# A change to a kernel

A Trainium2 kernel in Tile for eight cores. Each change is traced through the code before it is run; then its result is given, and at the end why.

## The inputs

From the reference program:

~~~python
kernel_name = 'mk_perceiver_d1_seqx_r8_e53472'
~~~

The reference program's inputs, by name, type and shape, before any split over the cores:

~~~text
x: bfloat16 [32, 64, 128]
ctx_1024: bfloat16 [32, 1601, 128]
L0_xattn_Wq: bfloat16 [128, 128]
L0_xattn_bq: bfloat16 [128]
L0_xattn_Wk: bfloat16 [128, 128]
L0_xattn_bk: bfloat16 [128]
L0_xattn_Wv: bfloat16 [128, 128]
L0_xattn_bv: bfloat16 [128]
L0_xattn_Wo: bfloat16 [128, 128]
L0_attn_w_qkv: bfloat16 [128, 384]
L0_attn_b_qkv: bfloat16 [384]
L0_attn_a_q: bfloat16 [8, 16]
L0_attn_b_q: bfloat16 [16, 8]
L0_attn_a_v: bfloat16 [8, 16]
L0_attn_b_v: bfloat16 [16, 8]
L0_attn_w_proj: bfloat16 [128, 128]
L0_attn_b_proj: bfloat16 [128]
L0_ffn_gate_w: bfloat16 [8, 128]
L0_ffn_w1: bfloat16 [8, 512, 128]
L0_ffn_w2: bfloat16 [8, 128, 512]
L0_ffn_w3: bfloat16 [8, 512, 128]
~~~

## The kernel

This version passes the check below.

~~~python
import concourse.bass as bass
from concourse import mybir
from concourse.kernels.custom_comms.mesh import tile_mesh_allgather_device
F32 = mybir.dt.float32
BF = mybir.dt.bfloat16
AF = mybir.ActivationFunctionType
ALU = mybir.AluOpType
AX = mybir.AxisListType
B, N, E, H, M = 4, 64, 128, 16, 1601
SCALE = 8 ** -0.5
SHIFT = -60.0
KAPQ, KAPK = 6.5, 8.0
SHARD = ("core_a", "core_b", "hbm")
def input_shard_spec():
    return {"x": (SHARD, None, None), "ctx_1024": (SHARD, None, None)}
def bc(ap, axis, n):
    return ap.unsqueeze(axis).broadcast_to([*ap.shape[:axis], n, *ap.shape[axis:]])
class K:
    def __init__(self, tc, ins, outs):
        self.tc, self.nc, self.ins, self.outs = tc, tc.nc, ins, outs
        self.uid = 0
    def sb(self, shape, dt, name, tag=None, bufs=None):
        kw = {}
        if bufs:
            kw["bufs"] = bufs
        return self.pool.tile(shape, dt, name=name, tag=tag or name, **kw)
    def pkv(self, shape, dt=F32):
        return self.psk.tile(shape, dt, name="pk", tag="pk")
    def pm(self, shape, dt=F32, g=0):
        if g:
            return self.pss.tile(shape, dt, name="s", tag="s")
        return self.psm.tile(shape, dt, name="pm", tag="pm")
    def load(self):
        nc, ins = self.nc, self.ins
        nc.scalar.preload_act_table_set("exp_and_others")
        self.ctxT = [self.sb([128, M], BF, f"ctxT{b}") for b in range(B)]
        self.xin = self.sb([128, 2, E], BF, "xin")
        self.wnat = self.sb([128, 4, E], BF, "wnat")
        self.rows = self.sb([16, E], BF, "rows")
        self.wqkv = self.sb([128, 384], BF, "wqkv")
        self.wproj = self.sb([128, E], BF, "wproj")
        self.bproj = self.sb([1, E], BF, "bproj")
        self.w1T = self.sb([128, 4096], BF, "w1T")
        self.w3T = self.sb([128, 4096], BF, "w3T")
        self.w2T = self.sb([128, 4, 1024], BF, "w2T")
        def ctx(b, lo, hi):
            nc.sync.dma_start_transpose(out=self.ctxT[b][:, lo:hi], in_=ins["ctx_1024"][b][lo:hi, :])
        def wl(q, i, k):
            q.dma_start(out=self.wnat[:, i, :], in_=ins["L0_xattn_" + k][:, :])
        nc.scalar.dma_start(out=self.xin[:], in_=ins["x"].rearrange("(g b) n d -> (b n) g d", b=2))
        ctx(0, 0, 512)
        wl(nc.scalar, 0, "Wk")
        wl(nc.scalar, 1, "Wq")
        wl(nc.scalar, 2, "Wv")
        ctx(0, 512, 1600)
        g = nc.gpsimd
        self.consts0()
        g.dma_start(out=self.rows[0:4, :], in_=ins["ctx_1024"][:, 1600, :])
        row = lambda n, lo, hi, at: g.dma_start(out=self.rows[at : at + (hi - lo) // 128, :], in_=ins[n][lo:hi].rearrange("(o d) -> o d", d=128))
        row("L0_xattn_bq", 0, 128, 4)
        self.consts1()
        row("L0_xattn_bv", 0, 128, 5)
        row("L0_attn_b_qkv", 0, 128, 6)
        row("L0_attn_b_qkv", 256, 384, 7)
        g.dma_start(out=self.rows[8:16, :], in_=ins["L0_ffn_gate_w"][:, :])
        wl(g, 3, "Wo")
        g.dma_start(out=self.wqkv[:], in_=ins["L0_attn_w_qkv"][:, :])
        g.dma_start(out=self.wproj[:], in_=ins["L0_attn_w_proj"][:, :])
        g.dma_start(out=self.bproj[:], in_=ins["L0_attn_b_proj"].rearrange("(o d) -> o d", o=1))
        self.lora = {}
        for k in ("q", "v"):
            a = self.sb([8, 16], BF, "la" + k)
            b_ = self.sb([16, 8], BF, "lb" + k)
            g.dma_start(out=a[:], in_=ins["L0_attn_a_" + k][:, :])
            g.dma_start(out=b_[:], in_=ins["L0_attn_b_" + k][:, :])
            self.lora[k] = (a, b_)
        for b in range(1, B):
            ctx(b, 0, 1600)
        nc.sync.dma_start_transpose(out=self.w1T[:], in_=ins["L0_ffn_w1"].rearrange("e h d -> (e h) d"))
        nc.sync.dma_start_transpose(out=self.w3T[:], in_=ins["L0_ffn_w3"].rearrange("e h d -> (e h) d"))
        nc.sync.dma_start_transpose(out=self.w2T[:], in_=ins["L0_ffn_w2"].rearrange("e d h -> (e d) h"))
    def consts0(self):
        g = self.nc.gpsimd
        self.half = self.sb([128, 1], F32, "half")
        g.memset(self.half[:], -0.5)
        self.ident = self.sb([128, 128], BF, "ident")
        g.memset(self.ident[:], 0.0)
        g.affine_select(out=self.ident[:], in_=self.ident[:], pattern=[[-1, 128]], base=0, channel_multiplier=1, compare_op=ALU.not_equal, fill=1.0)
        m16 = self.sb([128, 16], BF, "m16")
        g.memset(m16[:], 1.0)
        g.affine_select(out=m16[:], in_=m16[:], pattern=[[-8, 16]], base=0, channel_multiplier=1, compare_op=ALU.is_ge, fill=0.0)
        g.affine_select(out=m16[:], in_=m16[:], pattern=[[8, 16]], base=7, channel_multiplier=-1, compare_op=ALU.is_ge, fill=0.0)
        self.m16 = m16
    def consts1(self):
        g = self.nc.gpsimd
        self.ones = self.sb([1, 128], BF, "ones")
        g.memset(self.ones[:], 1.0)
        self.vaug = [self.sb([128, 13, 8, 17], BF, f"vaug{b}") for b in range(B)]
        for b in range(B):
            g.memset(self.vaug[b][:, :, :, 16:17], 1.0)
        self.v2aug = [self.sb([128, 8, 17], BF, f"v2aug{b}") for b in range(2)]
        for b in range(2):
            g.memset(self.v2aug[b][:, :, 16:17], 1.0)
    def masks(self):
        nc = self.nc
        m16 = self.m16
        self.par = self.sb([128, 2], F32, "par")
        nc.vector.tensor_reduce(out=self.par[:], in_=m16[:].rearrange("p (a b) -> p b a", b=2), axis=AX.X, op=ALU.add)
    def prep_w(self, i):
        nc = self.nc
        ps = self.pm([128, E], BF)
        nc.tensor.transpose(ps[:], self.wnat[:, i, :], self.ident[:])
        nc.vector.tensor_copy(self.wT[:, i, :], ps[:])
    def prep_rows(self):
        nc = self.nc
        ps = self.pm([128, 16], BF)
        nc.tensor.transpose(ps[:], self.rows[:], self.ident[0:16, 0:16])
        self.cols = self.sb([128, 16], BF, "cols")
        nc.vector.tensor_copy(self.cols[:], ps[:])
        self.gateT = self.cols[:, 8:16]
        self.biasf = self.sb([128, 4], F32, "biasf")
        nc.vector.tensor_copy(self.biasf[:], self.cols[:, 4:8])
        for b in range(B):
            nc.vector.tensor_copy(self.ctxT[b][:, 1600:1601], self.cols[:, b : b + 1])
    def prep2(self):
        nc = self.nc
        self.prep_w(3)
        yield
        self.wo2 = self.sb([128, 2, E], BF, "wo2")
        self.wp2 = self.sb([128, 2, E], BF, "wp2")
        for hh in range(2):
            nc.vector.tensor_scalar(out=self.wo2[:, hh, :], in0=self.wT[:, 3, :], scalar1=self.par[:, hh : hh + 1], scalar2=None, op0=ALU.mult)
            nc.vector.tensor_scalar(out=self.wp2[:, hh, :], in0=self.wproj[:], scalar1=self.par[:, hh : hh + 1], scalar2=None, op0=ALU.mult)
        yield
        i8 = self.ident[0:8, 0:8]
        r8 = self.sb([8, 16, 8], BF, "r8")
        nc.vector.tensor_copy(r8[:], bc(i8, 1, 16))
        self.wqv = self.sb([128, 2, E], BF, "wqv")
        self.bqv = self.sb([128, 2], BF, "bqv")
        self.bqf = self.sb([128, 2], F32, "bqf")
        for i, k in enumerate(("q", "v")):
            a, b_ = self.lora[k]
            bt = self.sb([16, 16, 8], BF, "bt" + k)
            nc.vector.tensor_copy(bt[:], bc(b_[:], 1, 16))
            yield
            ps = self.pm([16, 128])
            nc.tensor.matmul(ps[:], a[:], r8[:].rearrange("p a b -> p (a b)"), start=True, stop=True)
            aT = self.sb([16, 128], BF, "aT" + k)
            nc.vector.tensor_scalar(out=aT[:], in0=ps[:], scalar1=2.0, scalar2=None, op0=ALU.mult)
            yield
            ps2 = self.pm([128, 128])
            nc.tensor.matmul(ps2[:], aT[:], bt[:].rearrange("p a b -> p (a b)"), start=True, stop=True)
            m = self.sb([128, 16, 8], F32, "bdf" + k)
            nc.vector.tensor_tensor(out=m[:], in0=ps2[:].rearrange("p (a b) -> p a b", b=8), in1=bc(self.m16[:], 2, 8), op=ALU.mult)
            mb = self.sb([128, 128], BF, "bdm" + k)
            nc.vector.tensor_add(mb[:], m[:].rearrange("p a b -> p (a b)"), self.ident[:])
            wsl = self.wqkv[:, 0:128] if k == "q" else self.wqkv[:, 256:384]
            yield
            ps3 = self.pm([128, 128], BF)
            nc.tensor.transpose(ps3[:], wsl, self.ident[:])
            wt = self.sb([128, 128], BF, "wt" + k)
            nc.vector.tensor_copy(wt[:], ps3[:])
            yield
            ps4 = self.pm([128, 130])
            nc.tensor.matmul(ps4[:, 0:128], wt[:], mb[:], start=True, stop=True)
            nc.tensor.matmul(ps4[:, 128:129], mb[:], self.cols[:, 6 + i : 7 + i], start=True, stop=True)
            nc.vector.tensor_copy(self.wqv[:, i, :], ps4[:, 0:128])
            nc.vector.tensor_copy(self.bqv[:, i : i + 1], ps4[:, 128:129])
            nc.vector.tensor_copy(self.bqf[:, i : i + 1], ps4[:, 128:129])
            yield
        ps = self.pm([128, 2, E])
        nc.tensor.matmul(ps[:, 0, :], self.cols[:, 5:6].broadcast_to([128, 128]), self.wT[:, 3, :], start=True, stop=True)
        nc.tensor.matmul(ps[:, 1, :], self.bqv[:, 1:2].broadcast_to([128, 128]), self.wproj[:], start=True, stop=False)
        nc.tensor.matmul(ps[:, 1, :], self.ones[:], self.bproj[:], start=False, stop=True)
        self.crow = self.sb([128, 2, E], F32, "crow")
        nc.vector.tensor_copy(self.crow[:], ps[:])
        self.xc = self.sb([128, 2, E], F32, "xc")
        nc.gpsimd.tensor_tensor(self.xc[:], self.xin[:], bc(self.crow[:, 0, :], 1, 2), ALU.add)
        yield
    def layernorm(self, x, tag, g=0):
        nc = self.nc
        st = self.sb([128, 6], F32, "st" + tag, bufs=2)
        mv = self.sb([128, 2], F32, "mv" + tag, bufs=2)
        nc.vector.bn_stats(st[:], x)
        nc.vector.bn_aggr(mv[:], st[:])
        ve = self.sb([128, 1], F32, "ve" + tag, bufs=2)
        nc.vector.tensor_scalar(out=ve[:], in0=mv[:, 1:2], scalar1=1e-5, scalar2=None, op0=ALU.add)
        rs = self.sb([128, 1], F32, "rs" + tag, bufs=2)
        nc.gpsimd.tensor_tensor(rs[:], ve[:], self.half[:], ALU.pow)
        yield
        xn = self.sb([128, E], BF, "xn" + tag, bufs=2)
        nc.vector.tensor_scalar(out=xn[:], in0=x, scalar1=mv[:, 0:1], scalar2=rs[:, 0:1], op0=ALU.subtract, op1=ALU.mult)
        yield
        ps = self.pm([128, 128], BF, g)
        nc.tensor.transpose(ps[:], xn[:], self.ident[:])
        t = self.sb([128, 128], BF, "tp" + tag, bufs=2)
        nc.vector.tensor_copy(t[:], ps[:])
        yield
        return t
    def make_bd(self, qps, bias, tag, engines):
        nc = self.nc
        qc = self.sb([128, 128], BF, "qc" + tag, bufs=2)
        nc.vector.tensor_scalar(out=qc[:], in0=qps, scalar1=bias, scalar2=KAPQ, op0=ALU.add, op1=ALU.min)
        nc.vector.tensor_scalar(out=qc[:], in0=qc[:], scalar1=-KAPQ, scalar2=None, op0=ALU.max)
        out = []
        for bp, eng in enumerate(engines):
            bd = self.sb([128, 16, 64], BF, f"bd{tag}{bp}", bufs=2)
            q = qc[:, bp * 64 : bp * 64 + 64]
            for h0 in (0, 8):
                self.last_pool = eng.tensor_tensor(out=bd[:, h0 : h0 + 8], in0=bc(q, 1, 8), in1=bc(self.m16[:, h0 : h0 + 8], 2, 64), op=ALU.mult)
            out.append(bd)
        yield
        return out
    def q_pair(self, g):
        nc = self.nc
        xnT = yield from self.layernorm(self.xin[:, g, :], "a")
        ps = self.pm([128, 128])
        nc.tensor.matmul(ps[:], self.wT[:, 1, :], xnT[:], start=True, stop=True)
        self.bds[g] = yield from self.make_bd(ps[:], self.biasf[:, 0:1], "a", (nc.gpsimd if g else nc.vector, nc.gpsimd))
    def kv(self, b):
        nc = self.nc
        kt = self.kt[b] = self.sb([128, M], BF, f"kt{b}")
        for c0 in range(0, 13, 4):
            lo, hi = c0 * 128, min(M, c0 * 128 + 512)
            ps = self.pkv([128, 512])
            nc.tensor.matmul(ps[:, : hi - lo], self.wT[:, 0, :], self.ctxT[b][:, lo:hi], start=True, stop=True)
            nc.vector.tensor_scalar(out=kt[:, lo:hi], in0=ps[:, : hi - lo], scalar1=KAPK, scalar2=-KAPK, op0=ALU.min, op1=ALU.max)
            yield
            ps = self.pkv([128, 4, 8, 16])
            nch = min(4, 13 - c0)
            for j in range(nch):
                k0, k1 = (c0 + j) * 128, min(M, (c0 + j) * 128 + 128)
                nc.tensor.matmul(ps[: k1 - k0, j].rearrange("p a b -> p (a b)"), self.ctxT[b][:, k0:k1], self.wT[:, 2, :], start=True, stop=True)
            kp = 128 if nch == 4 else 65
            nc.vector.tensor_copy(self.vaug[b][:kp, c0 : c0 + nch, :, 0:16], ps[:kp, :nch])
            yield
    def scores(self, b, c):
        nc = self.nc
        k0, k1 = c * 128, min(M, c * 128 + 128)
        kp = k1 - k0
        bdf = self.bds[b // 2][b % 2][:].rearrange("p a n -> p (a n)")
        s = self.pss.tile([128, 1024], F32, name="s", tag="s")
        for i in range(2):
            nc.tensor.matmul(s[:kp, i * 512 : i * 512 + 512], self.kt[b][:, k0:k1], bdf[:, i * 512 : i * 512 + 512], start=True, stop=True)
        return s, kp
    def exp(self, s, kp):
        p = self.sb([128, 1024], BF, "p", bufs=6)
        self.nc.scalar.activation(p[:kp, :], s[:kp, :], AF.Exp, scale=SCALE, bias=SHIFT)
        return p
    def av(self, b, c, kp, p):
        if c == 0:
            self.po[b] = self.pso.tile([128, 8, 17], F32, name="po", tag="po")
        po = self.po[b]
        for hp in range(8):
            self.nc.tensor.matmul(po[:, hp, :], p[:kp, hp * 128 : hp * 128 + 128], self.vaug[b][:kp, c, hp, :], start=(c == 0 and hp == 0), stop=(c == 12 and hp == 7), skip_group_check=True)
    def normalise1(self, po, tag):
        nc = self.nc
        rd = self.sb([128, 8], F32, "rd" + tag, bufs=2)
        nc.vector.reciprocal(rd[:], po[:, :, 16])
        on = self.sb([128, 8, 16], BF, "on" + tag, bufs=2)
        nc.vector.tensor_tensor(out=on[:], in0=po[:, :, 0:16], in1=bc(rd[:], 2, 16), op=ALU.mult)
        return on
    def normalise2(self, on, tag, g=0):
        nc = self.nc
        ps = self.pkv([128, 128], BF) if tag == "x" else self.pm([128, 128], BF, g)
        nc.tensor.transpose(ps[:], on[:].rearrange("p a b -> p (a b)"), self.ident[:])
        t = self.sb([128, 128], BF, "ot" + tag, bufs=2)
        nc.vector.tensor_copy(t[:], ps[:])
        return t
    def project(self, ots, w2, g):
        nc = self.nc
        ps = self.pm([128, 128], F32, g)
        for bp in range(2):
            for hh in range(2):
                nc.tensor.matmul(ps[64 * bp : 64 * bp + 64, :], ots[bp][:, hh * 64 : hh * 64 + 64], w2[:, hh, :], start=(hh == 0), stop=(hh == 1))
        return ps
    def tail(self, g):
        nc = self.nc
        ps = self.project([self.ots[2 * g], self.ots[2 * g + 1]], self.wo2, g)
        x1 = self.sb([128, E], F32, "x1", bufs=2)
        nc.vector.tensor_add(x1[:], ps[:], self.xc[:, g, :])
        xnT = yield from self.layernorm(x1[:], "b", g)
        x1c = self.sb([128, E], F32, "x1c", bufs=2)
        nc.gpsimd.tensor_tensor(x1c[:], x1[:], self.crow[:, 1, :], ALU.add)
        ps = self.pm([128, 3, 128], F32, g)
        nc.tensor.matmul(ps[:, 0, :], self.wqv[:, 0, :], xnT[:], start=True, stop=True)
        nc.tensor.matmul(ps[:, 1, :], self.wqkv[:, 128:256], xnT[:], start=True, stop=True)
        nc.tensor.matmul(ps[:, 2, :], xnT[:], self.wqv[:, 1, :], start=True, stop=True)
        kc = self.sb([128, 128], BF, "kc", bufs=2)
        nc.vector.tensor_scalar(out=kc[:], in0=ps[:, 1, :], scalar1=KAPK, scalar2=-KAPK, op0=ALU.min, op1=ALU.max)
        bd = yield from self.make_bd(ps[:, 0, :], self.bqf[:, 0:1], "b", (nc.gpsimd, nc.gpsimd) if g == 0 else (nc.vector, nc.vector))
        if g == 0:
            self.hold = self.last_pool.ins
        va = self.v2aug[g]
        nc.vector.tensor_copy(va[:, :, 0:16], ps[:, 2, :].rearrange("p (a b) -> p a b", b=16))
        yield
        p = self.sb([128, 1024], BF, "p2", bufs=2)
        s = [self.pm([128, 512], F32, g) for i in range(2)]
        for i in range(2):
            for bp in range(2):
                nc.tensor.matmul(s[i][64 * bp : 64 * bp + 64, :], kc[:, bp * 64 : bp * 64 + 64], bd[bp][:, 8 * i : 8 * i + 8].rearrange("p a n -> p (a n)"), start=True, stop=True)
        for i in range(2):
            nc.scalar.activation(p[:, i * 512 : i * 512 + 512], s[i][:], AF.Exp, scale=SCALE, bias=SHIFT)
        if g:
            nc.scalar.preload_act_table_set("silu_and_others")
        yield
        ons = []
        for bp in range(2):
            po = self.pm([128, 8, 17], F32, g)
            for hp in range(8):
                nc.tensor.matmul(po[:, hp, :], p[64 * bp : 64 * bp + 64, hp * 128 : hp * 128 + 128], va[64 * bp : 64 * bp + 64, hp, :], start=(hp == 0), stop=(hp == 7), skip_group_check=True)
            ons.append(self.normalise1(po, "b"))
            yield
        ots = []
        for bp in range(2):
            ots.append(self.normalise2(ons[bp], "b", g))
        yield
        ps = self.project(ots, self.wp2, g)
        x2 = self.sb([128, E], F32, "x2", bufs=2)
        nc.vector.tensor_add(x2[:], ps[:], x1c[:])
        xT = yield from self.layernorm(x2[:], "c", g)
        ps = self.pm([128, 8], F32, g)
        nc.tensor.matmul(ps[:], xT[:], self.gateT, start=True, stop=True)
        sc = self.sb([128, 8], F32, "sc", bufs=2)
        nc.vector.tensor_copy(sc[:], ps[:])
        top = self.sb([128, 8], F32, "top", bufs=2)
        nc.vector.max(top[:], sc[:])
        mid = self.sb([128, 1], F32, "mid", bufs=2)
        nc.vector.tensor_scalar(out=mid[:], in0=top[:, 0:1], scalar1=top[:, 1:2], scalar2=-0.5, op0=ALU.add, op1=ALU.mult)
        yield
        ex = self.sb([128, 8], F32, "ex", bufs=2)
        nc.scalar.activation(ex[:], sc[:], AF.Tanh, bias=mid[:, 0:1])
        em = self.sb([128, 8], F32, "em", bufs=2)
        nc.vector.tensor_scalar(out=em[:], in0=sc[:], scalar1=top[:, 1:2], scalar2=(0.25 if g == 0 else 0.5), op0=ALU.is_ge, op1=ALU.mult)
        yield
        cw = self.sb([128, 8], F32, "cw", bufs=2)
        nc.vector.scalar_tensor_tensor(out=cw[:], in0=ex[:], scalar=1.0, in1=em[:], op0=ALU.add, op1=ALU.mult)
        self.moe_in[g] = (x2, xT, cw)
        yield
    def moe_down(self, g, e, hs):
        nc = self.nc
        py = self.pkv([128, 128])
        for c in range(4):
            nc.tensor.matmul(py[:], hs[c], self.w2T[:, c, e * 128 : e * 128 + 128], start=(c == 0), stop=(c == 3))
        x2, _, cw = self.moe_in[g]
        src = x2 if e == 0 else self.acc[g]
        dst = self.sb([128, E], F32, "acc", bufs=4) if e < 7 else None
        nc.vector.scalar_tensor_tensor(out=(dst[:] if dst else self.res[:, g, :]), in0=py[:], scalar=cw[:, e : e + 1], in1=src[:], op0=ALU.mult, op1=ALU.add)
        self.acc[g] = dst
    def up(self, g, e, cs, dst):
        for w, t in zip((self.w1T, self.w3T), dst):
            for i, c in enumerate(cs):
                self.nc.tensor.matmul(t[:, i * 128 : i * 128 + 128], w[:, e * 512 + c * 128 : e * 512 + c * 128 + 128], self.moe_in[g][1][:], start=True, stop=True)
    def moe_slow(self, g):
        nc = self.nc
        halves = [(e, k) for e in range(8) for k in range(2)]
        def up(e, k):
            t = self.pm([128, 2, 256])
            self.up(g, e, (2 * k, 2 * k + 1), (t[:, 0], t[:, 1]))
            return t
        cur = up(*halves[0])
        hs = []
        yield
        for i, (e, k) in enumerate(halves):
            th = self.sb([128, 256], BF, "th", bufs=2)
            nc.scalar.activation(th[:], cur[:, 0], AF.Tanh, scale=0.5)
            nxt = up(*halves[i + 1]) if i < 15 else None
            if k == 0 and e > 0:
                self.moe_down(g, e - 1, hs)
                hs = []
            yield
            u = self.sb([128, 256], BF, "u", bufs=2)
            nc.vector.scalar_tensor_tensor(out=u[:], in0=th[:], scalar=1.0, in1=cur[:, 0], op0=ALU.add, op1=ALU.mult)
            h = self.sb([128, 256], BF, "h", bufs=4)
            nc.vector.tensor_tensor(out=h[:], in0=u[:], in1=cur[:, 1], op=ALU.mult)
            hs += [h[:, 0:128], h[:, 128:256]]
            cur = nxt
        yield
        self.moe_down(g, 7, hs)
        yield
    def moe_fast(self, g):
        nc = self.nc
        def up(e):
            t = self.pss.tile([128, 1024], F32, name="s", tag="s")
            self.up(g, e, range(4), (t[:, 0:512], t[:, 512:1024]))
            return t
        cur = up(0)
        prev = None
        for e in range(8):
            nxt = up(e + 1) if e < 7 else None
            if prev:
                self.moe_down(g, e - 1, prev)
            u = self.sb([128, 512], BF, "uf", bufs=2)
            nc.scalar.activation(u[:], cur[:, 0:512], AF.Silu)
            h = self.sb([128, 512], BF, "hf", bufs=2)
            nc.vector.tensor_tensor(out=h[:], in0=u[:], in1=cur[:, 512:1024], op=ALU.mult)
            prev = [h[:, c * 128 : c * 128 + 128] for c in range(4)]
            cur = nxt
        self.moe_down(g, 7, prev)
    def finish_batch(self, b):
        on = self.normalise1(self.po[b], "x")
        yield
        self.ots[b] = self.normalise2(on, "x")
        yield
    def run(self):
        tc, nc = self.tc, self.nc
        with tc.sbuf_pool(name="sb", bufs=1) as self.pool, tc.psum_pool(name="pss", bufs=2) as self.pss, tc.psum_pool(name="pso", bufs=1) as self.pso, tc.psum_pool(name="psk", bufs=1) as self.psk, tc.psum_pool(name="psm", bufs=2) as self.psm:
            self.res = self.sb([128, 2, E], BF, "res")
            self.every = [self.sb([128, 8, E], BF, f"every{g}") for g in range(2)]
            self.wT = self.sb([128, 4, E], BF, "wT")
            self.kt, self.po, self.ots, self.bds, self.moe_in, self.acc = {}, {}, {}, {}, {}, {}
            with tc.manual_schedule():
                self.body()
            tc.hold_ready_signals([list(range(8))], self.hold)
            for g in range(2):
                tile_mesh_allgather_device(tc, self.every[g][:], self.res[:, g, :], "R p f -> S p R f", replica_groups=[list(range(8))])
                nc.sync.dma_start(out=self.outs[0].rearrange("(r g b) n d -> (b n) g r d", g=2, b=2)[:, g], in_=self.every[g][:])
    def body(self):
        self.load()
        self.masks()
        q0 = self.q_pair(0)
        next(q0)
        self.prep_w(0)
        next(q0)
        self.prep_w(1)
        next(q0)
        self.prep_rows()
        for _ in q0:
            pass
        kvg = (x for b in range(B) for x in self.kv(b))
        next(kvg)
        self.prep_w(2)
        next(kvg)
        self.done = set()
        def fillers():
            yield from self.prep2()
            yield from self.q_pair(1)
            while 1 not in self.done:
                yield
            yield from self.tail(0)
            self.fast_fill = False
            yield from self.moe_slow(0)
        self.fast_fill = True
        fg = fillers()
        chunks = [(b, c) for b in range(B) for c in range(13)]
        s = self.scores(*chunks[0])
        prev = None
        urgent = None
        for t, (b, c) in enumerate(chunks):
            p = self.exp(*s)
            cur = (b, c, s[1], p)
            if t + 1 < len(chunks):
                s = self.scores(*chunks[t + 1])
            if prev:
                self.av(*prev)
                if prev[1] == 12:
                    urgent = self.finish_batch(prev[0])
            prev = cur
            next(kvg, None)
            if urgent:
                try:
                    next(urgent)
                except StopIteration:
                    urgent = None
                    self.done.add(b - 1)
            for _ in range(2 if self.fast_fill else 1):
                next(fg, None)
        self.av(*prev)
        for _ in self.finish_batch(3):
            pass
        t1 = self.tail(1)
        while next(t1, 1) is None:
            next(fg, None)
        for _ in fg:
            pass
        self.moe_fast(1)
def kernel(tc, ins, outs):
    K(tc, ins, outs).run()
~~~

## The check

Each version is built for the chip and then run in the instruction-level simulator with its race detector on. The run must end, and the outputs must be finite and agree with the reference within bounds. A version can fail by a data race, a semaphore race, a deadlock, NaN or inf, wrong values, a read of memory that it has not written, or a refusal by the build. The simulator fills memory that was never written with NaN and refuses most reads of bytes that still belong to an earlier tile. Tile gives a tile its slot at its first write; tiles of one tag take their slots in the order in which the code first writes them, while other ready work may be reordered; a deadlock over slots is found when the kernel is built.

## Change 1, to the kernel above

~~~diff
--- before.py
+++ after.py
@@ -36,7 +36,8 @@
         self.ctxT = [self.sb([128, M], BF, f"ctxT{b}") for b in range(B)]
         self.xin = self.sb([128, 2, E], BF, "xin")
         self.wnat = self.sb([128, 4, E], BF, "wnat")
-        self.rows = self.sb([16, E], BF, "rows")
+        self.rowsA = self.sb([5, E], BF, "rowsA")
+        self.rowsB = self.sb([12, E], BF, "rowsB")
         self.wqkv = self.sb([128, 384], BF, "wqkv")
         self.wproj = self.sb([128, E], BF, "wproj")
         self.bproj = self.sb([1, E], BF, "bproj")
@@ -53,17 +54,21 @@
         wl(nc.scalar, 1, "Wq")
         wl(nc.scalar, 2, "Wv")
         ctx(0, 512, 1600)
+        nc.sync.dma_start(out=self.rowsA[0:4, :], in_=ins["ctx_1024"][:, 1600, :])
+        for b in range(1, B):
+            ctx(b, 0, 1600)
+        nc.sync.dma_start_transpose(out=self.w1T[:], in_=ins["L0_ffn_w1"].rearrange("e h d -> (e h) d"))
+        nc.sync.dma_start_transpose(out=self.w3T[:], in_=ins["L0_ffn_w3"].rearrange("e h d -> (e h) d"))
+        nc.sync.dma_start_transpose(out=self.w2T[:], in_=ins["L0_ffn_w2"].rearrange("e d h -> (e d) h"))
+        self.consts0()
+    def load2(self):
+        nc, ins = self.nc, self.ins
         g = nc.gpsimd
-        self.consts0()
-        g.dma_start(out=self.rows[0:4, :], in_=ins["ctx_1024"][:, 1600, :])
-        row = lambda n, lo, hi, at: g.dma_start(out=self.rows[at : at + (hi - lo) // 128, :], in_=ins[n][lo:hi].rearrange("(o d) -> o d", d=128))
-        row("L0_xattn_bq", 0, 128, 4)
-        self.consts1()
-        row("L0_xattn_bv", 0, 128, 5)
-        row("L0_attn_b_qkv", 0, 128, 6)
-        row("L0_attn_b_qkv", 256, 384, 7)
-        g.dma_start(out=self.rows[8:16, :], in_=ins["L0_ffn_gate_w"][:, :])
-        wl(g, 3, "Wo")
+        row = lambda n, lo, hi, at: g.dma_start(out=self.rowsB[at : at + (hi - lo) // 128, :], in_=ins[n][lo:hi].rearrange("(o d) -> o d", d=128))
+        g.dma_start(out=self.wnat[:, 3, :], in_=ins["L0_xattn_Wo"][:, :])
+        row("L0_xattn_bv", 0, 128, 0)
+        row("L0_attn_b_qkv", 0, 384, 1)
+        g.dma_start(out=self.rowsB[4:12, :], in_=ins["L0_ffn_gate_w"][:, :])
         g.dma_start(out=self.wqkv[:], in_=ins["L0_attn_w_qkv"][:, :])
         g.dma_start(out=self.wproj[:], in_=ins["L0_attn_w_proj"][:, :])
         g.dma_start(out=self.bproj[:], in_=ins["L0_attn_b_proj"].rearrange("(o d) -> o d", o=1))
@@ -74,13 +79,9 @@
             g.dma_start(out=a[:], in_=ins["L0_attn_a_" + k][:, :])
             g.dma_start(out=b_[:], in_=ins["L0_attn_b_" + k][:, :])
             self.lora[k] = (a, b_)
-        for b in range(1, B):
-            ctx(b, 0, 1600)
-        nc.sync.dma_start_transpose(out=self.w1T[:], in_=ins["L0_ffn_w1"].rearrange("e h d -> (e h) d"))
-        nc.sync.dma_start_transpose(out=self.w3T[:], in_=ins["L0_ffn_w3"].rearrange("e h d -> (e h) d"))
-        nc.sync.dma_start_transpose(out=self.w2T[:], in_=ins["L0_ffn_w2"].rearrange("e d h -> (e d) h"))
     def consts0(self):
         g = self.nc.gpsimd
+        g.dma_start(out=self.rowsA[4:5, :], in_=self.ins["L0_xattn_bq"].rearrange("(o d) -> o d", o=1))
         self.half = self.sb([128, 1], F32, "half")
         g.memset(self.half[:], -0.5)
         self.ident = self.sb([128, 128], BF, "ident")
@@ -92,18 +93,20 @@
         g.affine_select(out=m16[:], in_=m16[:], pattern=[[8, 16]], base=7, channel_multiplier=-1, compare_op=ALU.is_ge, fill=0.0)
         self.m16 = m16
     def consts1(self):
-        g = self.nc.gpsimd
+        v = self.nc.vector
+        self.vaug = [self.sb([128, 13, 8, 17], BF, f"vaug{b}") for b in range(B)]
+        self.v2aug = [self.sb([128, 8, 17], BF, f"v2aug{b}") for b in range(2)]
+        for t in self.vaug:
+            v.memset(t[:, :, :, 16:17], 1.0)
+        for t in self.v2aug:
+            v.memset(t[:, :, 16:17], 1.0)
         self.ones = self.sb([1, 128], BF, "ones")
-        g.memset(self.ones[:], 1.0)
-        self.vaug = [self.sb([128, 13, 8, 17], BF, f"vaug{b}") for b in range(B)]
-        for b in range(B):
-            g.memset(self.vaug[b][:, :, :, 16:17], 1.0)
-        self.v2aug = [self.sb([128, 8, 17], BF, f"v2aug{b}") for b in range(2)]
-        for b in range(2):
-            g.memset(self.v2aug[b][:, :, 16:17], 1.0)
+        v.memset(self.ones[:], 1.0)
     def masks(self):
         nc = self.nc
         m16 = self.m16
+        self.mask8 = self.sb([128, 8], BF, "mask8")
+        nc.vector.tensor_add(self.mask8[:], m16[:, 0:8], m16[:, 8:16])
         self.par = self.sb([128, 2], F32, "par")
         nc.vector.tensor_reduce(out=self.par[:], in_=m16[:].rearrange("p (a b) -> p b a", b=2), axis=AX.X, op=ALU.add)
     def prep_w(self, i):
@@ -113,19 +116,24 @@
         nc.vector.tensor_copy(self.wT[:, i, :], ps[:])
     def prep_rows(self):
         nc = self.nc
-        ps = self.pm([128, 16], BF)
-        nc.tensor.transpose(ps[:], self.rows[:], self.ident[0:16, 0:16])
-        self.cols = self.sb([128, 16], BF, "cols")
+        ps = self.pm([128, 5], BF)
+        nc.tensor.transpose(ps[:], self.rowsA[:], self.ident[0:5, 0:5])
+        self.colsA = self.sb([128, 5], BF, "colsA")
+        nc.vector.tensor_copy(self.colsA[:], ps[:])
+        self.bqf0 = self.sb([128, 1], F32, "bqf0")
+        nc.vector.tensor_copy(self.bqf0[:], self.colsA[:, 4:5])
+    def prep2(self):
+        nc = self.nc
+        for b in range(B):
+            nc.vector.tensor_copy(self.ctxT[b][:, 1600:1601], self.colsA[:, b : b + 1])
+        yield
+        self.prep_w(3)
+        yield
+        ps = self.pm([128, 12], BF)
+        nc.tensor.transpose(ps[:], self.rowsB[:], self.ident[0:12, 0:12])
+        self.cols = self.sb([128, 12], BF, "cols")
         nc.vector.tensor_copy(self.cols[:], ps[:])
-        self.gateT = self.cols[:, 8:16]
-        self.biasf = self.sb([128, 4], F32, "biasf")
-        nc.vector.tensor_copy(self.biasf[:], self.cols[:, 4:8])
-        for b in range(B):
-            nc.vector.tensor_copy(self.ctxT[b][:, 1600:1601], self.cols[:, b : b + 1])
-    def prep2(self):
-        nc = self.nc
-        self.prep_w(3)
-        yield
+        self.gateT = self.cols[:, 4:12]
         self.wo2 = self.sb([128, 2, E], BF, "wo2")
         self.wp2 = self.sb([128, 2, E], BF, "wp2")
         for hh in range(2):
@@ -163,13 +171,13 @@
             yield
             ps4 = self.pm([128, 130])
             nc.tensor.matmul(ps4[:, 0:128], wt[:], mb[:], start=True, stop=True)
-            nc.tensor.matmul(ps4[:, 128:129], mb[:], self.cols[:, 6 + i : 7 + i], start=True, stop=True)
+            nc.tensor.matmul(ps4[:, 128:129], mb[:], self.cols[:, 1 + 2 * i : 2 + 2 * i], start=True, stop=True)
             nc.vector.tensor_copy(self.wqv[:, i, :], ps4[:, 0:128])
             nc.vector.tensor_copy(self.bqv[:, i : i + 1], ps4[:, 128:129])
             nc.vector.tensor_copy(self.bqf[:, i : i + 1], ps4[:, 128:129])
             yield
         ps = self.pm([128, 2, E])
-        nc.tensor.matmul(ps[:, 0, :], self.cols[:, 5:6].broadcast_to([128, 128]), self.wT[:, 3, :], start=True, stop=True)
+        nc.tensor.matmul(ps[:, 0, :], self.cols[:, 0:1].broadcast_to([128, 128]), self.wT[:, 3, :], start=True, stop=True)
         nc.tensor.matmul(ps[:, 1, :], self.bqv[:, 1:2].broadcast_to([128, 128]), self.wproj[:], start=True, stop=False)
         nc.tensor.matmul(ps[:, 1, :], self.ones[:], self.bproj[:], start=False, stop=True)
         self.crow = self.sb([128, 2, E], F32, "crow")
@@ -197,26 +205,32 @@
         nc.vector.tensor_copy(t[:], ps[:])
         yield
         return t
-    def make_bd(self, qps, bias, tag, engines):
+    def clampq(self, qps, bias, tag):
         nc = self.nc
         qc = self.sb([128, 128], BF, "qc" + tag, bufs=2)
         nc.vector.tensor_scalar(out=qc[:], in0=qps, scalar1=bias, scalar2=KAPQ, op0=ALU.add, op1=ALU.min)
         nc.vector.tensor_scalar(out=qc[:], in0=qc[:], scalar1=-KAPQ, scalar2=None, op0=ALU.max)
-        out = []
-        for bp, eng in enumerate(engines):
-            bd = self.sb([128, 16, 64], BF, f"bd{tag}{bp}", bufs=2)
-            q = qc[:, bp * 64 : bp * 64 + 64]
-            for h0 in (0, 8):
-                self.last_pool = eng.tensor_tensor(out=bd[:, h0 : h0 + 8], in0=bc(q, 1, 8), in1=bc(self.m16[:, h0 : h0 + 8], 2, 64), op=ALU.mult)
-            out.append(bd)
-        yield
-        return out
+        return qc
+    def blockdiag(self, qc, bp, eng, tag, mask):
+        nh = mask.shape[1]
+        bd = self.sb([128, nh, 64], BF, f"bd{tag}{bp}", bufs=2)
+        q = qc[:, bp * 64 : bp * 64 + 64]
+        for h0 in range(0, nh, 8):
+            self.last_pool = eng.tensor_tensor(out=bd[:, h0 : h0 + 8], in0=bc(q, 1, 8), in1=bc(mask[:, h0 : h0 + 8], 2, 64), op=ALU.mult)
+        return bd
     def q_pair(self, g):
         nc = self.nc
         xnT = yield from self.layernorm(self.xin[:, g, :], "a")
         ps = self.pm([128, 128])
         nc.tensor.matmul(ps[:], self.wT[:, 1, :], xnT[:], start=True, stop=True)
-        self.bds[g] = yield from self.make_bd(ps[:], self.biasf[:, 0:1], "a", (nc.gpsimd if g else nc.vector, nc.gpsimd))
+        qc = self.clampq(ps[:], self.bqf0[:], "a")
+        yield
+        if g == 0:
+            self.bds[0] = self.blockdiag(qc, 0, nc.vector, "a", self.m16)
+            yield
+        else:
+            self.bds[2] = self.blockdiag(qc, 0, nc.gpsimd, "a", self.m16)
+        self.bds[2 * g + 1] = self.blockdiag(qc, 1, nc.gpsimd, "a", self.m16)
     def kv(self, b):
         nc = self.nc
         kt = self.kt[b] = self.sb([128, M], BF, f"kt{b}")
@@ -238,7 +252,7 @@
         nc = self.nc
         k0, k1 = c * 128, min(M, c * 128 + 128)
         kp = k1 - k0
-        bdf = self.bds[b // 2][b % 2][:].rearrange("p a n -> p (a n)")
+        bdf = self.bds[b][:].rearrange("p a n -> p (a n)")
         s = self.pss.tile([128, 1024], F32, name="s", tag="s")
         for i in range(2):
             nc.tensor.matmul(s[:kp, i * 512 : i * 512 + 512], self.kt[b][:, k0:k1], bdf[:, i * 512 : i * 512 + 512], start=True, stop=True)
@@ -288,9 +302,10 @@
         nc.tensor.matmul(ps[:, 2, :], xnT[:], self.wqv[:, 1, :], start=True, stop=True)
         kc = self.sb([128, 128], BF, "kc", bufs=2)
         nc.vector.tensor_scalar(out=kc[:], in0=ps[:, 1, :], scalar1=KAPK, scalar2=-KAPK, op0=ALU.min, op1=ALU.max)
-        bd = yield from self.make_bd(ps[:, 0, :], self.bqf[:, 0:1], "b", (nc.gpsimd, nc.gpsimd) if g == 0 else (nc.vector, nc.vector))
-        if g == 0:
-            self.hold = self.last_pool.ins
+        qc = self.clampq(ps[:, 0, :], self.bqf[:, 0:1], "b")
+        bd = [self.blockdiag(qc, 1, nc.gpsimd, "b", self.mask8)]
+        self.hold = self.hold or self.last_pool.ins
+        bd.insert(0, self.blockdiag(qc, 0, nc.vector, "b", self.mask8))
         va = self.v2aug[g]
         nc.vector.tensor_copy(va[:, :, 0:16], ps[:, 2, :].rearrange("p (a b) -> p a b", b=16))
         yield
@@ -298,7 +313,7 @@
         s = [self.pm([128, 512], F32, g) for i in range(2)]
         for i in range(2):
             for bp in range(2):
-                nc.tensor.matmul(s[i][64 * bp : 64 * bp + 64, :], kc[:, bp * 64 : bp * 64 + 64], bd[bp][:, 8 * i : 8 * i + 8].rearrange("p a n -> p (a n)"), start=True, stop=True)
+                nc.tensor.matmul(s[i][64 * bp : 64 * bp + 64, :], kc[64 * i : 64 * i + 64, bp * 64 : bp * 64 + 64], bd[bp][64 * i : 64 * i + 64].rearrange("p a n -> p (a n)"), start=True, stop=True)
         for i in range(2):
             nc.scalar.activation(p[:, i * 512 : i * 512 + 512], s[i][:], AF.Exp, scale=SCALE, bias=SHIFT)
         if g:
@@ -401,6 +416,7 @@
         on = self.normalise1(self.po[b], "x")
         yield
         self.ots[b] = self.normalise2(on, "x")
+        self.done.add(b)
         yield
     def run(self):
         tc, nc = self.tc, self.nc
@@ -408,6 +424,7 @@
             self.res = self.sb([128, 2, E], BF, "res")
             self.every = [self.sb([128, 8, E], BF, f"every{g}") for g in range(2)]
             self.wT = self.sb([128, 4, E], BF, "wT")
+            self.hold = None
             self.kt, self.po, self.ots, self.bds, self.moe_in, self.acc = {}, {}, {}, {}, {}, {}
             with tc.manual_schedule():
                 self.body()
@@ -417,55 +434,63 @@
                 nc.sync.dma_start(out=self.outs[0].rearrange("(r g b) n d -> (b n) g r d", g=2, b=2)[:, g], in_=self.every[g][:])
     def body(self):
         self.load()
+        self.consts1()
         self.masks()
         q0 = self.q_pair(0)
         next(q0)
+        self.load2()
         self.prep_w(0)
+        kvg = (x for b in range(B) for x in self.kv(b))
+        kvn = 1
         next(q0)
         self.prep_w(1)
         next(q0)
         self.prep_rows()
-        for _ in q0:
-            pass
-        kvg = (x for b in range(B) for x in self.kv(b))
+        next(q0)
         next(kvg)
+        next(q0)
         self.prep_w(2)
-        next(kvg)
         self.done = set()
         def fillers():
+            for _ in q0:
+                yield
+            yield
+            yield from self.q_pair(1)
             yield from self.prep2()
-            yield from self.q_pair(1)
             while 1 not in self.done:
                 yield
             yield from self.tail(0)
-            self.fast_fill = False
             yield from self.moe_slow(0)
-        self.fast_fill = True
         fg = fillers()
         chunks = [(b, c) for b in range(B) for c in range(13)]
         s = self.scores(*chunks[0])
-        prev = None
+        pend = []
         urgent = None
         for t, (b, c) in enumerate(chunks):
             p = self.exp(*s)
-            cur = (b, c, s[1], p)
             if t + 1 < len(chunks):
-                s = self.scores(*chunks[t + 1])
-            if prev:
-                self.av(*prev)
-                if prev[1] == 12:
-                    urgent = self.finish_batch(prev[0])
-            prev = cur
-            next(kvg, None)
-            if urgent:
-                try:
+                s2 = self.scores(*chunks[t + 1])
+            n = 0
+            while pend and n < 2 and not (urgent and pend[0][1] == 0):
+                a = pend.pop(0)
+                self.av(*a)
+                n += 1
+                if a[1] == 12:
+                    urgent = self.finish_batch(a[0])
                     next(urgent)
-                except StopIteration:
+                    break
+            else:
+                if urgent:
+                    next(urgent)
                     urgent = None
-                    self.done.add(b - 1)
-            for _ in range(2 if self.fast_fill else 1):
-                next(fg, None)
-        self.av(*prev)
+            pend.append((b, c, s[1], p))
+            s = s2
+            while kvn < min(32, (t + 5) * 8 / 13):
+                next(kvg)
+                kvn += 1
+            next(fg, None)
+        for a in pend:
+            self.av(*a)
         for _ in self.finish_batch(3):
             pass
         t1 = self.tail(1)
~~~

### Trace

1. Hunks in order.
 - `rows` [16,128] is split into `rowsA` [5,128] and `rowsB` [12,128].
 - `load` keeps the context and weight DMAs on `nc.sync` and `nc.scalar`, then calls `consts0`. The gpsimd DMAs move to `load2`, which loads `b_qkv` as three rows.
 - `consts0` gains the `rowsA[4:5]` DMA. `consts1` memsets move from gpsimd to vector.
 - `masks` adds `mask8` [128,8].
 - `prep_rows` transposes `rowsA` into `colsA`. The copies into `ctxT[b][:, 1600:1601]` move from `prep_rows` to the head of `prep2`. `cols` is now [128,12], made in `prep2`.
 - `make_bd` becomes `clampq` and `blockdiag`; `bds` is keyed by batch.
 - `tail` uses `mask8` with a 64-row contraction.
 - `finish_batch` sets `done`; `run` sets `self.hold = None`.
 - `body` reorders `fillers`, `kvg` and the chunk loop, with a `pend` list.

2. `rowsA` and `rowsB`: is every row written? `rowsA[0:4]` comes from sync and `rowsA[4:5]` from `consts0`, so all five rows are written before `prep_rows`. `rowsB` row 0 is bv, rows 1..3 are the 384 `b_qkv` values, and rows 4..11 are the gate. Index `1 + 2 * i` gives 1 (q) and 3 (v); `gateT` is columns 4:12; column 0 is bv. All agree.

3. The `[128, 5]` BF transpose has an odd count. The Trainium skill's PSUM page says that a 2-byte transpose writes pairs and pairs the last slot with zero, so only the half-word after element 4 is touched. The copy reads exactly five columns, so nothing is lost.

4. `mask8` and the 64-row contraction. `m16` column a is 1 on partitions 8a..8a+7. `mask8` column a is 1 on 8a..8a+7 and 64+8a..64+8a+7. With i=1, `bd[bp][64:128]` for column a selects head 8+a, and `kc[64:128, ...]` supplies its keys. Output is 8*64 = 512 columns into `s[i]`. Row tile i writes only tile `s[i]`, so the two row tiles use different PSUM tiles. Values agree with the old form.

5. `pend` and `urgent`. At t=0 `pend` is empty. At t=1 it holds chunk 0, which is consumed. At t=13 it holds chunk (0,12): `av` runs, then `next(urgent)` normalises, and `break` skips the `else`. At t=14 `pend[0][1]` is 0 and `urgent` is set, so the `else` runs `normalise2` and `done.add(0)`. At t=15 two entries are drained. `pend` stays short against 6 slots of `p`, and `po` is reused only after its read. The loop closes cleanly.

6. Moved write: who fills `ctxT[b][:, 1600:1601]` before its first reader? The DMAs cover only `lo:hi` = 0:512, 512:1600 for b=0 and 0:1600 for the others. Column 1600 comes only from `nc.vector.tensor_copy(self.ctxT[b][:, 1600:1601], self.colsA[:, b : b + 1])`, now in `prep2`. Readers are the `kv` blocks with c0=12: `lo=1536`, `hi=min(1601, 2048)=1601` for K, and k0..k1 = 1536..1601 for V. In `kv(0)` the nexts are K0, V0, K4, V4, K8, V8, K12, V12, so K12 is next number 7.

7. When is next 7 called? Before the loop there is one next and `kvn = 1`, so `kvn` counts nexts made. The bound is (t+5)*8/13.
 - t=0: 3.08, `kvn` goes 1→4.
 - t=1: 3.69, none.
 - t=2: 4.31, →5.
 - t=3: 4.92, none.
 - t=4: 5.54, →6.
 - t=5: 6.15, →7. K12 is issued here.
 - t=7: 7.38, →8, which is V12.

8. When does `prep2` begin? `q0` yields three times in `layernorm`, once after `clampq`, and once after `bds[0]`. The body makes five nexts on it. Then `next(fg, None)` is called once per t, after the `kvn` loop.
 - fg 1 (t=0): `q0` resumes, makes `bds[1]` and ends, so `for _ in q0` yields nothing; the bare `yield` stops here.
 - fg 2, 3, 4 (t=1, 2, 3): the three `layernorm` yields of `q_pair(1)`.
 - fg 5 (t=4): `clampq`, then yield.
 - fg 6 (t=5): `bds[2]` and `bds[3]`, which have no yield in the g=1 branch, then `prep2` starts and writes column 1600 for all b.

9. Both fall at t=5, with `while kvn < ...: next(kvg)` placed before `next(fg, None)`. So K12 of batch 0 reads `self.ctxT[0][:, 1536:1601]` while column 1600 has no earlier writer in the code. Could Tile place the copy first? Dependencies follow the code's order, so the later copy becomes a write after the matmul's read, which forbids moving it ahead. Could a DMA have filled it? Step 6 lists them, and none reaches 1600. The suspicion stands on every schedule.

10. Consequence: the matmul streams column 1600 of `ctxT[0]` never written, held as NaN. Its result goes to `ps[:, 64]` and then `kt[:, 1600]`, which `scores(0, 12)` uses at t=11. V12 at t=7 comes after the copy and is sound. Batches 1 to 3 start at next 9, at t=9, after the copy, and are sound too.

11. Remaining kv deadlines. V0 is issued at t=0 before `av(0,0)` at t=1. K4 at t=0 precedes `scores(0,4)` at t=3. K8 at t=2 precedes t=7. `bds[1]` exists from t=0 and `bds[2]` from t=5. `self.cols` is made in `prep2` before its readers there and in `tail`. `hold` is first set in `tail(0)` and then kept by `or`.

12. Weighing: the row remap, half-contraction and `pend` order hold. The one fault is the read of unwritten `ctxT[0][:, 1600]` by K12, one filler step before its write. It is certain and comes early, at t=5. It would be met as an uninitialised read. The forecast is a failure by reading never-written memory.

Verdict before the run: it reads memory that it has not written, or goes out of bounds (chance of passing: 4 in 100).

### Result

The version read memory that it had not written, or went out of bounds.

~~~text
concourse.bass_interp.WorkerFailure: Worker process crashed during simulation: 1 (exit code 1), 2 (exit code 1), 3 (exit code 1), 4 (exit code 1), 5 (exit code 1), 6 (exit code 1), 7 (exit code 1), 8 (exit code 1)
Worker 1 raised RuntimeError: Attempt to read data for sbuf tensor ctxT0_116 (id: 10) accessed memory that's partially uninitialized
(The other workers' errors are in this exception's `raised`, and on stderr.)
~~~

## Trying a fix

Steps 6 to 10 found this fault: tensor `ctxT0_116` is `self.ctxT[0]`, and its uninitialized part is column 1600, read by K12 at t=5. The copy for batch 0 must precede its K12 matmul; making all four copies in the filler's first step does so and keeps `prep_rows` short.

~~~diff
--- before.py
+++ after.py
@@ -125,7 +125,4 @@
     def prep2(self):
         nc = self.nc
-        for b in range(B):
-            nc.vector.tensor_copy(self.ctxT[b][:, 1600:1601], self.colsA[:, b : b + 1])
-        yield
         self.prep_w(3)
         yield
@@ -455,4 +452,6 @@
             for _ in q0:
                 yield
+            for b in range(B):
+                self.nc.vector.tensor_copy(self.ctxT[b][:, 1600:1601], self.colsA[:, b : b + 1])
             yield
             yield from self.q_pair(1)
~~~

The first filler call, at t=0, now finishes `q0` and writes column 1600 of all four context tiles, five loop turns before K12 of batch 0. `colsA` exists by then, and the DMAs write disjoint columns. Dropping one yield moves the rest of `prep2` one turn earlier, while its PSUM tiles are still used within their own steps. No space is added. The remaining risk is a later fault, in the half contraction or the collectives, that the early crash hid. Chance of passing: 88 in 100.

The patched version passed the check.

The run confirms that column 1600 is now written before K12 reads it and that no later fault that the check can find was hidden behind it; the patched version was not run on a chip. The patch cures the fault. It gives up the place of the copies in `prep2` and one yield there, whose removal was not tested alone. Each copy could also stand in `kv(b)`, ahead of its block with `c0 == 12`.

## Why change 1 failed

The deciding rule is that dependencies follow the order of the code, so a copy issued after the matmul cannot supply it. The fault comes from the order in which the two generators are advanced at t=5, `kvg` before `fg`. The original kernel was protected because `prep_rows` wrote the column before any `kv` step. A chip would multiply leftover bytes into key 1600 of batch 0 (not run), so it would be harmed too.

The trace in hindsight. Steps 7 to 9 decided it, and they hold: they set `kvn` against the filler steps and found both at t=5, with `next(kvg)` ahead of `next(fg, None)`. Step 1 is loose in sending the gpsimd DMAs to `load2`, since the one for `rowsA[0:4]` goes to `nc.sync`, as step 2 says, and the one for `rowsA[4:5]` to `consts0`. The first run settles that the checker refuses the read before the NaN that step 10 describes could spread. The patched version, in which the copies come at t=0, passed, which agrees with the count and with step 12's finding that this was the one fault.

To carry over. When a write moves from straight-line set-up into a generator, count that generator's yields against the loop that advances the reader, and compare the iteration and the order within it in which each is first issued.
